# A change to a kernel

A Trainium2 kernel in raw Bass. Each change is traced through the code before it is run; then its result is given, and at the end why.

## The inputs

From the reference program:

~~~python
kernel_name = 'mk_early_fusion_d1_tok_img768_r4_2a2ab4'
~~~

The reference program's inputs, by name, type and shape:

~~~text
x: float32 [32, 3, 96, 96]
txt: float32 [32, 128, 192]
L0_tok_ln1_g: float32 [768]
L0_tok_ln1_b: float32 [768]
L0_tok_W_lin: float32 [768, 192]
L0_tok_b_lin: float32 [192]
L0_tok_ln2_g: float32 [192]
L0_tok_ln2_b: float32 [192]
L0_tok_pos_embedding: float32 [1, 37, 192]
L0_tok_cls_token: float32 [1, 1, 192]
L0_attn_Wq: float32 [192, 192]
L0_attn_bq: float32 [192]
L0_attn_Wk: float32 [192, 192]
L0_attn_bk: float32 [192]
L0_attn_Wv: float32 [192, 192]
L0_attn_bv: float32 [192]
L0_ffn_ln1_g: float32 [192]
L0_ffn_ln1_b: float32 [192]
L0_ffn_in_w: float32 [576, 192]
L0_ffn_in_b: float32 [576]
L0_ffn_out_w: float32 [192, 192]
L0_ffn_out_b: float32 [192]
L0_ffn_mlp_w1: float32 [192, 768]
L0_ffn_mlp_b1: float32 [768]
L0_ffn_mlp_w2: float32 [768, 192]
L0_ffn_mlp_b2: float32 [192]
L0_ffn_ln2_g: float32 [192]
L0_ffn_ln2_b: float32 [192]
L0_ffn_gate_w: float32 [4, 192]
L0_ffn_gate_b: float32 [4]
L0_ffn_exp_w1: float32 [4, 192, 768]
L0_ffn_exp_b1: float32 [4, 768]
L0_ffn_exp_w2: float32 [4, 768, 192]
L0_ffn_exp_b2: float32 [4, 192]
~~~

## The kernel

This version passes the check below. Parts that the changes do not touch are left out, as marked.

~~~python
from contextlib import ExitStack
import numpy as np
import concourse.bass as bass
from concourse import mybir
F32 = mybir.dt.float32
F32R = mybir.dt.float32r
ALU = mybir.AluOpType
ACT = mybir.ActivationFunctionType
AX_X = mybir.AxisListType.X
I32 = mybir.dt.int32
P = 128
B = 32
NPATCH = 36
NIMG = NPATCH + 1
NTXT = 128
S = NIMG + NTXT
SE = S + S % 2
D = 192
DA = D + 1
PD = 768
HID = 768
NH = 12
HD = D // NH
NE = 4
NF = NE + 1
PAIRS = B // 2
KP = PD // P
KH = HID // P
KD = (128, 64)
KA = (128, 65)
EPS = 1e-5
TB = 120
TG = 4
GT = TB * TG
GROUPS = B * S // GT
ROWS = B * S
# ... lines 37 to 44 stand in the diff
LIST_ROWS = NE * REGION + GT
BLOCKS = LIST_ROWS // GT
FILL = 3
assert BLOCKS % FILL == 0 and BLOCKS // FILL == PAIRS - 1
# ... lines 49 to 64 left out
        self.sem, self.eng, self.base, self.k = sem, eng, 0, 0
    def at(self, base):
        self.base, self.k = base, 0
    def link(self, ins):
        self.k += 1
        ins.then_inc(self.sem, 1)
        self.eng.wait_ge(self.sem, self.base + self.k)
# ... lines 72 to 74 left out
def build_program(nc, a, out):
    ctx = ExitStack()
    def sem(name):
# ... lines 78 to 84 stand in the diff
    PS = ctx.enter_context(nc.psum_tensor("PS", [P, 8, 512], F32))
    ident = sb(ctx, "ident", [P, P])
# ... lines 87 to 92 left out
    gwf = sb(ctx, "gwf", [P, 2, NE])
    gbb = sb(ctx, "gbb", [P, NE])
    token_id = sb(ctx, "token_id", [TB, GROUPS, TG], I32)
# ... lines 96 to 107 left out
    VL = sb(one, "VL", [P, 3, D])
    MT = sb(one, "MT", [P, 2, D])
    MI = sb(one, "MI", [P, D])
# ... lines 111 to 120 left out
    own = sb(one, "own", [P, 4])
    qb = sb(one, "qb", [P, 6])
    Q = sb(one, "Q", [P, 6, 2 * D])
    K = sb(one, "K", [P, 2, 2, NIMG + S])
    VX = sb(one, "VX", [P, 2, 2, NH, 32])
# ... lines 126 to 145 left out
        at = 0
# ... lines 147 to 157 left out
    H1 = sb(one, "H1", [P, 3, D])
# ... lines 159 to 164 left out
    two = ctx
# ... lines 166 to 175 left out
    b2r = sb(two, "b2r", [P, NF, D], F32R)
# ... lines 177 to 179 left out
    st2 = sb(two, "st2", [TB, TG, 6])
    mv2 = sb(two, "mv2", [TB, TG, 2])
    ve2 = sb(two, "ve2", [TB, TG])
    rs2 = sb(two, "rs2", [TB, TG])
    lg = sb(two, "lg", [TB, TG, NE])
# ... lines 185 to 191 left out
    gex = sb(two, "gex", [TB, TG, NE])
    den = sb(two, "den", [TB, TG])
    flag = sb(two, "flag", [TB, 4])
    nth = sb(two, "nth", [TB, TOPK])
    region = sb(two, "region", [TB, NE])
    carry = sb(two, "carry", [TB, NE])
    pos = sb(two, "pos", [TB, TG, NE])
    pick = sb(two, "pick", [TB, TG, TOPK, NE])
    dest_f = sb(two, "dest_f", [TB, TG, TOPK])
    dest = sb(two, "dest", [TB, 2, TG, TOPK], I32)
# ... lines 202 to 218 left out
    cs = sb(two, "cs", [TB, TILES, TG])
    ids = sb(two, "ids", [TB, TILES, TG], I32)
    XH = sb(two, "XH", [P, 2, GT], F32R)
    XL = sb(two, "XL", [P, 2, GT], F32R)
# ... lines 223 to 235 stand in the diff
    const_in = sem("const_in")
    ident_ready = sem("ident_ready")
# ... lines 238 to 245 left out
    dve_step = sem("dve_step")
# ... lines 247 to 264 left out
    h1_stored = sem("h1_stored")
# ... lines 266 to 293 left out
    raw_in = [sem(f"raw_in{f}") for f in range(NF)]
# ... lines 295 to 297 left out
    w2hi_ready = sem("w2hi_ready")
    w2lo_ready = sem("w2lo_ready")
# ... lines 300 to 306 stand in the diff
    zfT_ps = sem("zfT_ps")
    zf_ready = sem("zf_ready")
    gate_ps = sem("gate_ps")
    ldiff_ready = sem("ldiff_ready")
    lexp_ready = sem("lexp_ready")
    sel_ready = sem("sel_ready")
# ... lines 313 to 319 stand in the diff
    hid_ready = sem("hid_ready")
    down_ps = sem("down_ps")
    down_read = sem("down_read")
# ... lines 323 to 330 stand in the diff
    w1_in = [sem("w1_in0"), sem("w1_in1")]
    meta_ready = sem("meta_ready")
# ... lines 333 to 336 left out
    def probT_views(g):
# ... lines 338 to 340 left out
        dst = PT[:, 3 * r + c, :, :]
        if t < 2:
# ... lines 343 to 348 stand in the diff
    NCONST = 4
    NVEC = 14
    def bc(ap, n):
        return ap.rearrange("(o d) -> o d", o=1).to_broadcast([n, ap.shape[-1]])
    @block.sync
    def _(sp):
        sp.wait_ge(zeroed, 1)
        def load_patches(i):
            for b in range(2):
                sp.dma_start(XP[64 * b + 1:64 * b + NIMG, :],
                             a["patches"][bass.ds(2 * i + b, 1)].rearrange("o n d -> (o n) d")).then_inc(patches_in, 16)
        def load_text(i):
            sp.dma_start(H[:, 0:2, :], a["txt"][bass.ds(2 * i, 2)].rearrange("b p d -> p b d")).then_inc(txt_in, 16)
# ... lines 362 to 367 left out
        def store_tile(i, src, dst, done):
            sp.dma_start(dst[bass.ds(2 * i, 2), NIMG:S, :].rearrange("b p d -> p b d"), src[:, 0:2, :]).then_inc(done, 16)
            for b in range(2):
                sp.dma_start(dst[bass.ds(2 * i + b, 1), 0:NIMG, :].rearrange("o n d -> (o n) d"),
                             src[64 * b:64 * b + NIMG, 2, :]).then_inc(done, 16)
        def next_patches(i):
            sp.wait_ge(xn_ready, i)
# ... lines 375 to 381 stand in the diff
            sp.wait_ge(x1_ready, i + 1)
            store_tile(i, X1, x1d, x1_stored)
# ... lines 384 to 390 left out
        def load_raw(f):
            s = raw_in[f]
            w1 = a["mlp_w1"] if f == 0 else a["exp_w1"][f - 1]
            w2 = a["mlp_w2"] if f == 0 else a["exp_w2"][f - 1]
            sp.dma_start(rw1[:, f, 0, :], w1[0:P, :]).then_inc(s, 16)
            for r in range(2):
                sp.dma_start(rw1[64 * r:64 * r + 64, f, 1, :], w1[P:D, :]).then_inc(s, 16)
            sp.dma_start(rw2[:, f, :, :], w2.rearrange("(k p) d -> p k d", p=P)).then_inc(s, 16)
# ... lines 399 to 412 left out
        def fill(n):
            for k in range(FILL):
                to = listd[bass.ds(n * FILL * GT + k * GT, GT), :].rearrange("(a p) c -> p a c", p=TB)
                sp.dma_start(to, empty[:, :, :]).then_inc(filled, 16)
        sp.wait_ge(empty_ready, 3)
        sp.dma_start(out[ROWS:ROWS + GT, :].rearrange("(a p) d -> p a d", p=TB), empty[:, :, 0:D]).then_inc(filled, 16)
# ... lines 419 to 427 left out
        x1_store(PAIRS - 4)
        h1_store(PAIRS - 2, True)
# ... lines 430 to 436 stand in the diff
        sp.wait_ge(x1_stored, (PAIRS - 3) * 48 + 1)
        for n in range(XBUF):
            load_x(n)
        x1_store(PAIRS - 3)
# ... lines 441 to 465 stand in the diff
                         w1d[bass.ds(e, 1)].rearrange("o p h -> (o p) h")).then_inc(w1_in[at], 16)
        def load_tile(i, at):
            start = sp.value_load(plan[0:1, 1, i:i + 1], min_val=0, max_val=LIST_ROWS - GT)
# ... lines 469 to 484 stand in the diff
            sp.wait_ge(actT_ps, GROUPS + i - 1)
            sp.wait_ge(meta_ready, i - 1)
            load_tile(i, i % 2)
            sp.wait_ge(up_ps, (GROUPS + i - 1) * KH)
            load_w1(i, i % 2)
        for w in range(2):
            sp.wait_ge(added[w], 16 * TG * ((TILES + 1 - w) // 2))
        assert nvec[0] == NVEC, nvec
    @block.gpsimd
    def _(pool):
# ... lines 495 to 507 left out
        nc.gpsimd.memset(PX[:, :, :, S:NTXT + 64], 0.0).then_inc(pool_step, 1)
# ... lines 509 to 512 left out
        for half in range(2):
            own = VX[64 * half:64 * half + NIMG, 1, :, :, HD:HD + 1].rearrange("p b (g s r) e -> p (b g) s r e", s=2, r=2)
# ... lines 515 to 519 left out
        nc.gpsimd.iota(empty[:, :, D + NE].bitcast(I32), [[TB, TG]], base=ROWS, channel_multiplier=1).then_inc(empty_ready, 1)
        nc.gpsimd.iota(token_id[:, :, :], [[GT, GROUPS], [TB, TG]], base=0, channel_multiplier=1).then_inc(empty_ready, 1)
# ... lines 522 to 551 left out
        pool.wait_ge(x1_ready, PAIRS)
# ... lines 553 to 562 left out
        nc.gpsimd.memset(ZF[64:P, 1, :], 0.0).then_inc(pool_step, 1)
        pool.wait_ge(pool_step, 10)
        for e in range(NE):
            nc.gpsimd.memset(region[:, e:e + 1], float(e * REGION))
            nc.gpsimd.memset(carry[:, e:e + 1], float(e * REGION))
            nc.gpsimd.memset(expert_no[:, e:e + 1], float(e))
        for k in range(TOPK):
# ... lines 570 to 611 stand in the diff
        def copy(dst, src, scale=1.0):
            return nc.scalar.activation(dst, src, ACT.Copy, scale=scale)
# ... lines 614 to 619 left out
        def transposed(dst, bank, rows, ready):
            copy(dst[:, 0, :, :], PS[:, bank, 0:2 * D].rearrange("p (b c) -> p b c", b=2))
            copy(dst[0:rows, 1, :, :], PS[0:rows, bank + 1, 0:2 * D].rearrange("p (b c) -> p b c", b=2)).then_inc(ready, 1)
        def exps(i, u):
# ... lines 624 to 626 left out
            for c in range(3):
                for r in range(2):
                    to = r * (NTXT + 64)
# ... lines 630 to 643 left out
        def lin_y(j):
            for m in range(2):
                act.wait_ge(lin_y_ps, j * 2 + m + 1)
                copy(YB[0:KA[m], m, :, :], PS[0:KA[m], 6 + m, 0:2 * S].rearrange("p (b q) -> p b q", b=2)).then_inc(lin_y_ready, 1)
        def lin_v(j):
            act.wait_ge(lin_v_ps, j + 1)
            copy(VL[:, 0:2, :], PS[:, 6, 0:2 * D].rearrange("p (b d) -> p b d", b=2))
            copy(VL[:, 2, :], PS[:, 7, 0:D]).then_inc(lin_v_ready, 1)
        def lin_m(j):
# ... lines 653 to 655 left out
            copy(MI[:, 0:S], PS[:, 7, 0:S]).then_inc(lin_m_ready, 1)
# ... lines 657 to 660 left out
        def queries(j):
            for m, vs in ((0, (0, 2)), (0, (1, 3)), (2, (4,)), (2, (5,))):
# ... lines 663 to 665 left out
                for v in vs:
                    to = Q[:, v, :].rearrange("p (b q) -> p b q", b=2)[:, :, 0:S]
# ... lines 668 to 671 left out
        def contextsT(i, b):
# ... lines 673 to 675 left out
            copy(CT[:, 0:2, 2 * P + 64 * b:2 * P + 64 * b + NIMG], src[:, :, P:S]).then_inc(ctxT_ready, 1)
        def w1_high(f):
            if f == 0:
                act.wait_ge(v_ready, PAIRS)
                act.wait_ge(ub_ready, PAIRS)
# ... lines 681 to 739 left out
        act.wait_ge(x1_ready, PAIRS)
# ... lines 741 to 746 left out
        def gate_input(n):
            act.wait_ge(zfT_ps, n + 1)
            for k in range(2):
                last = scaled(k, ZF[0:KD[k], k, :])
            last.then_inc(zf_ready, 1)
        def row_high(i):
            at = xbuf(i)
            act.wait_ge(actT_ps, GROUPS + i + 1)
            act.wait_ge(actT_ready, GROUPS + i)
# ... lines 756 to 759 left out
        def gelu(base, m, bias):
            act.wait_ge(up_ps, base + m + 1)
            act.wait_ge(hid_ready, base + m + 1)
            nc.scalar.activation(GF[:, m % 3, :], PS[:, 2 + m % 2, 0:GT], ACT.Gelu, bias=bias, scale=1.0).then_inc(gelu_ready, 1)
        def mlp_gelus(n, ms):
            for m in ms:
                gelu(n * KH, m, b1c[:, 0, m:m + 1])
                act.wait_ge(gelu_ready, n * KH + m + 1 + 2)
# ... lines 768 to 779 stand in the diff
                    w2_high(f)
        for n in range(GROUPS):
            step(n, n % 2)
        def turn(i):
            base = (GROUPS + i + 1) * KH
            if i + 1 in (0, EARLY):
                act.wait_ge(plan_ready, 1 if i < 0 else 2)
            e = act.value_load(plan[0:1, 0, i + 1:i + 2], min_val=0, max_val=NE - 1)
            for m in range(KH):
                gelu(base, m, b1c[:, bass.ds(e + 1, 1), m:m + 1].rearrange("p a b -> p (a b)"))
                if m == KH // 2 - 1 and i < 0:
                    row_high(i + 2)
                if m == KH // 2 - 1 and i == 0:
                    gate_input(GROUPS - 1)
            if i >= 0 and i + 2 < TILES:
                row_high(i + 2)
# ... lines 796 to 798 left out
    def _(dve):
        steps = Steps(dve_step, dve)
        tt, ts, cp = nc.vector.tensor_tensor, nc.vector.tensor_scalar, nc.vector.tensor_copy
# ... lines 802 to 808 left out
        cp(fb_rep[0:64, 1, :], fb[0:64, 1:2].to_broadcast([64, P])).then_inc(setup_dve, 1)
# ... lines 810 to 813 left out
        tt(vb[:, :], vb[:, :], PS[:, 4, 0:D], ALU.add).then_inc(setup_dve, 1)
# ... lines 815 to 827 left out
        nc.vector.memset(mx[:, 0, 0:1], 0.0).then_inc(h1_stored, 1)
# ... lines 829 to 831 left out
        def stats(j, k, src, n, wide=False):
# ... lines 833 to 838 left out
            ts(ve[:, k - 1, 0:n], mv[:, k - 1, 0:n, 1], EPS, None, ALU.add).then_inc(var_ready[k - 1], 1)
# ... lines 840 to 861 left out
        def lin_out(j):
            dve.wait_ge(lin_ps, j + 1)
            dve.wait_ge(h1_stored, j * 48 + 1)
            tt(H1[:, 0:2, :], PS[:, 6:8, 0:D], H[:, 0:2, :], ALU.add)
            for b in range(2):
                rows = slice(64 * b, 64 * b + 64)
# ... lines 868 to 871 left out
        def u_stats(j, first):
            if not first:
                dve.wait_ge(ub_ready, j)
            normed(j, 4, lambda t: H1[:, t, :], lambda t: U[:, t, :], 3).then_inc(u_ready, 1)
            dve.wait_ge(u_ready, j + 1)
            stats(j, 5, lambda t: U[:, t, :], 3)
        def z_low(j):
            dve.wait_ge(zT_high, j + 1)
            tt(ZL[:, :], PS[:, 6, 0:2 * D], ZH[:, :].bitcast(F32), ALU.subtract)
            tt(ZS[64:P, :], PS[0:64, 7, 0:2 * D], ZS[0:64, :].bitcast(F32), ALU.subtract).then_inc(zT_ready, 1)
# ... lines 882 to 895 left out
        def probsT(i, *gs):
            for g in gs:
                dve.wait_ge(probT_ps, i * 18 + g + 1)
                cp(*probT_views(g)).then_inc(probT_dve_ready, 1)
        def keys(j, m):
            dve.wait_ge(qk_ps, j * 3 + (0, 3, 2)[m])
            def part(src, to, at, key, n):
# ... lines 903 to 912 left out
        def contextsT(i):
# ... lines 914 to 916 left out
            cp(CT[:, 2, 2 * P:3 * P].rearrange("p (b q) -> p b q", b=2)[:, :, 0:NIMG], src[:, :, P:S]).then_inc(ctxT2_ready, 1)
        def contexts(i):
            for t in range(3):
# ... lines 920 to 922 left out
                tt(CN[:, t, :].rearrange("p (h e) -> p h e", h=NH), src[:, :, 0:HD],
                   rec[:, t, :].unsqueeze(2).to_broadcast([P, NH, HD]), ALU.mult).then_inc(ctx_ready, 1)
        def normedT(i):
            dve.wait_ge(cnT_ps, i + 1)
            cp(CNT[:, 0, :], PS[:, 0, 0:3 * P])
            cp(CNT[:, 1, :], PS[:, 1, 0:3 * P]).then_inc(cnT_ready, 1)
        def x1_out(i):
# ... lines 930 to 933 left out
            tt(X1[:, 2, :], PS[:, 4, 0:D], UB[:, 2, :], ALU.add).then_inc(x1_ready, 1)
        def w1_low(f):
            dve.wait_ge(w1hi_ready, f + 1)
            for k in range(2):
                last = tt(w1_parts(f)[:, 2 * k + 1, :], rw1[:, f, k, :], w1_parts(f)[:, 2 * k, :].bitcast(F32), ALU.subtract)
            last.then_inc(w1lo_ready, 1)
        def w2_low(f):
            dve.wait_ge(w2hi_ready, f + 1)
            tt(w2r[:, f, :, D:2 * D], rw2[:, f, :, :], w2r[:, f, :, 0:D].bitcast(F32), ALU.subtract).then_inc(w2lo_ready, 1)
# ... lines 943 to 1004 left out
        before = steps.base + steps.k
# ... lines 1006 to 1014 left out
        def token_low(n, at):
            dve.wait_ge(actT_hi, n + 1)
            tt(XL[:, at, :], PS[:, 0, 0:GT], XH[:, at, :].bitcast(F32), ALU.subtract)
            tt(XS[64:P, at, :], PS[0:64, 1, 0:GT], XS[0:64, at, :].bitcast(F32), ALU.subtract).then_inc(actT_ready, 1)
        nc.vector.memset(mx[:, 0, 0:1], 0.0).then_inc(hid_ready, 3)
        nc.vector.memset(mx[:, 0, 1:2], 0.0).then_inc(gelu_ready, 2)
        nc.vector.memset(mx[:, 0, 2:3], 0.0).then_inc(down_read, 4)
        cp(pad[:, :], ident[:, 0:1]).then_inc(phase_done, 1)
# ... lines 1023 to 1033 left out
        def row_low(i):
# ... lines 1035 to 1037 left out
            tt(XS[64:P, at, :], ZF[0:64, 1, :], XS[0:64, at, :].bitcast(F32), ALU.subtract).then_inc(actT_ready, 1)
        def mlp_hidden(n, ms):
            for m in ms:
                dve.wait_ge(high_ready, n * KH + m + 1)
                tt(GL[0][:, m, :], GF[:, m % 3, :], GH[0][:, m, :].bitcast(F32), ALU.subtract).then_inc(hid_ready, 1)
        def row_hidden(i, at, ms):
            base = (GROUPS + i) * KH
            for m in ms:
                dve.wait_ge(gelu_ready, base + m + 1 + 2)
                steps.link(cp(GH[at][:, m, :], GF[:, m % 3, :]))
                tt(GL[at][:, m, :], GF[:, m % 3, :], GH[at][:, m, :].bitcast(F32), ALU.subtract).then_inc(hid_ready, 1)
# ... lines 1049 to 1064 stand in the diff
            for t in range(TG):
                last = nc.vector.bn_aggr(mv2[:, t, :], st2[:, t, :])
# ... lines 1067 to 1083 stand in the diff
            lj = lg[:, :, :].unsqueeze(2).to_broadcast([TB, TG, NE, NE])
            le = lg[:, :, :].unsqueeze(3).to_broadcast([TB, TG, NE, NE])
            tt(gtm[:, :, :, :], lj, le, ALU.is_gt)
            steps.link(tt(eqm[:, :, :, :], lj, le, ALU.is_equal))
            steps.link(tt(eqm[:, :, :, :], eqm[:, :, :, :],
                          tri[0:TB, :, :].unsqueeze(1).to_broadcast([TB, TG, NE, NE]), ALU.mult))
            steps.link(tt(gtm[:, :, :, :], gtm[:, :, :, :], eqm[:, :, :, :], ALU.add))
            steps.link(nc.vector.tensor_reduce(rank[:, :, :], gtm[:, :, :, :], AX_X, ALU.add))
            ts(sel[:, :], rank[:, :, :].rearrange("p t e -> p (t e)"), float(TOPK), None, ALU.is_lt).then_inc(sel_ready, 1)
# ... lines 1093 to 1109 stand in the diff
                          pos[:, :, :].unsqueeze(2).to_broadcast([TB, TG, TOPK, NE]), ALU.mult))
            steps.link(nc.vector.tensor_reduce(dest_f[:, :, :], pick[:, :, :, :], AX_X, ALU.add))
            cp(dest[:, at, :, :], dest_f[:, :, :]).then_inc(dest_ready, 1)
        def row_meta(i, at, q):
            dve.wait_ge(rows_in[at], 16 * q + 16)
            steps.link(tt(cs4[:, :, :], RT[:, at, :, D:D + NE], one_hot[:, i, :].unsqueeze(1).to_broadcast([TB, TG, NE]), ALU.mult))
            nc.vector.tensor_reduce(cs[:, i, :], cs4[:, :, :], AX_X, ALU.add)
            cp(ids[:, i, :], RT[:, at, :, D + NE].bitcast(I32)).then_inc(meta_ready, 1)
# ... lines 1118 to 1124 left out
        def assign(lo, n):
# ... lines 1126 to 1135 left out
            ts(plan[:, 1, lo:lo + n], tile_start[:, 0:n], float(LIST_ROWS - GT), None, ALU.min).then_inc(plan_ready, 1)
        def plan_early():
            tiles_of_lists(ALU.is_ge, 1)
            steps.link(nc.vector.tensor_reduce(full[:, :], ntile_gt[:, :, :], AX_X, ALU.add))
            running_sum(full)
            steps.link(ts(ntile[:, :], ahead[:, :], -1.0, None, ALU.mult))
            steps.link(ts(taken[:, :], ntile[:, :], float(EARLY), 0.0, ALU.add, ALU.max))
            tt(taken[:, :], taken[:, :], full[:, :], ALU.min)
            assign(0, EARLY)
        def plan_late():
            tiles_of_lists(ALU.is_gt, 0)
            steps.link(nc.vector.tensor_reduce(ntile[:, :], ntile_gt[:, :, :], AX_X, ALU.add))
            steps.link(tt(full[:, :], ntile[:, :], taken[:, :], ALU.subtract))
            running_sum(full)
            steps.link(tt(ntile[:, :], taken[:, :], ahead[:, :], ALU.subtract))
            assign(EARLY, TILES - EARLY)
        def step(n):
# ... lines 1153 to 1186 stand in the diff
            at, q = i % 2, i // 2
            dve.wait_ge(meta_ready, i + 1)
            if q > 0:
                dve.wait_ge(added[at], 16 * TG * q)
            for t in ts_of:
                dve.wait_ge(down_ps, (GROUPS + i) * TG + t + 1)
                w = cs[:, i, t:t + 1]
                steps.link(ts(YO[:, at, t, :], PS[0:TB, 4 + t, 0:D], w, None, ALU.mult))
                stt(YO[:, at, t, :], PS[0:TB, 4 + t, D:2 * D], w, YO[:, at, t, :], ALU.mult, ALU.add).then_inc(down_read, 1)
                dve.wait_ge(down_read, (GROUPS + i + 1) * TG + t + 1)
                cp(flag[:, t:t + 1], ident[0:TB, 0:1]).then_inc(y_ready, 1)
        def rows_next(i):
            if i < TILES:
                row_low(i)
                row_meta(i, i % 2, i // 2)
# ... lines 1202 to 1238 stand in the diff
    def _(pe):
        def mm(o, l, r, start=True, stop=True):
            return nc.tensor.matmul(o, l, r, start=start, stop=stop)
        def tr(o, x, rows=P):
            return nc.tensor.transpose(o, x, ident[0:rows, 0:rows])
# ... lines 1244 to 1275 left out
        def scores(i, u, first=False):
# ... lines 1277 to 1286 left out
            for c in range(3):
                for half in range(2):
                    rows = slice(64 * half, 64 * half + 64)
# ... lines 1290 to 1329 left out
        def lin_y(j):
            pe.wait_ge(xaT_ready, j + 1)
            for m in range(2):
                for k in range(2):
                    last = mm(PS[0:KA[m], 6 + m, 0:2 * S].rearrange("p (b q) -> p b q", b=2), AT[0:KA[k], k, P * m:P * m + KA[m]],
                              XAT[0:KA[k], k, :, 0:S], k == 0, k == 1)
                last.then_inc(lin_y_ps, 1)
        def lin_v(j):
            pe.wait_ge(lin_y_ready, j * 2 + 1)
            for b in range(2):
# ... lines 1340 to 1347 stand in the diff
            pe.wait_ge(lin_v_ready, j + 1)
            for b in range(2):
# ... lines 1350 to 1367 stand in the diff
            if patch:
                pe.wait_ge(xnT_ready, j + 2)
            transpose_set(Z, 6, KD, zT_ps)
        def split_product(o, ws, cols, weights_stay, first_of=None):
            zh, zl, zs = (cols(t) for t in (ZH, ZL, ZS))
            parts = ((ws[:, 0], zh), (ws[:, 1], zh), (ws[:, 0], zl), (ws[:, 2], zs), (ws[:, 3], zs))
# ... lines 1374 to 1494 left out
        def transpose_group(x, ps):
            for t in range(TG):
                for k in range(2):
                    last = tr(PS[0:KD[k], k, TB * t:TB * t + TB], x[:, t, P * k:P * k + KD[k]], TB)
            last.then_inc(ps, 1)
        def tokens_in(n):
            pe.wait_ge(x_in[n % XBUF], 16 * (n // XBUF) + 16)
            transpose_group(X[:, n % XBUF, :, :], actT_ps)
# ... lines 1503 to 1513 stand in the diff
                mm(o, w(0, m), xl, False, False)
                mm(o, w(1, m), xh, False, False)
                mm(o, w(2, m), xs, False, False)
                mm(o, w(3, m), xs, False, True).then_inc(up_ps, 1)
# ... lines 1518 to 1573 stand in the diff
        pe.wait_ge(w1lo_ready, 1)
        for n in range(GROUPS):
            step(n, n % 2)
        def turn(i):
            at, last = i % 2, GROUPS - 1
            if i + 1 < TILES:
# ... lines 1580 to 1590 stand in the diff
                    pe.wait_ge(plan_ready, 2)
                if i == 0:
                    pe.wait_ge(plan_ready, 1)
                    pe.wait_ge(w2lo_ready, NF)
# ... lines 1595 to 1612 stand in the diff
_RENAMED = {
    "txt": "txt", "lnp_g": "L0_tok_ln1_g", "lnp_b": "L0_tok_ln1_b", "W_lin": "L0_tok_W_lin", "b_lin": "L0_tok_b_lin",
    "ln2_g": "L0_tok_ln2_g", "ln2_b": "L0_tok_ln2_b", "pos": "L0_tok_pos_embedding", "cls": "L0_tok_cls_token",
# ... lines 1616 to 1622 left out
def attention_constants(np_, v):
# ... lines 1624 to 1634 left out
    for k in range(2):
        rows, n = slice(128 * k, 128 * k + KD[k]), KD[k]
# ... lines 1637 to 1639 left out
        for at in range(0, 128, n):
            to = slice(at, at + n)
# ... lines 1642 to 1674 left out
~~~

## The check

Each version is built for the chip and then run in the instruction-level simulator with its race detector on. The run must end, and the outputs must be finite and agree with the reference within bounds. A version can fail by a data race, a semaphore race, a deadlock, NaN or inf, wrong values, a read of memory that it has not written, or a refusal by the build. The simulator fills memory that was never written with NaN and refuses most reads of bytes that still belong to an earlier tile.

## Change 1, to the kernel above

~~~diff
--- before.py
+++ after.py
@@ -37,8 +37,9 @@
 assert GROUPS * GT == ROWS
 TOPK = 2
 RC = D + NE + 1
-XBUF = 3
-EARLY_GROUPS = GROUPS - 4
+XBUF = 4
+RBUF = 3
+EARLY_GROUPS = GROUPS - 5
 EARLY = -(-(EARLY_GROUPS * GT * TOPK - NE * (GT - 1)) // GT)
 TILES = (ROWS * TOPK) // GT + NE - 1
 REGION = ROWS
@@ -78,7 +79,7 @@
         return ctx.enter_context(nc.semaphore(name))
     def sb(stack, name, shape, dt=F32):
         return stack.enter_context(nc.sbuf_tensor(name, shape, dt))
-    h1d = nc.dram_tensor("h1_scratch", [B, S, D], F32, kind="Internal").ap()
+    h1_out = out[0:ROWS, :].rearrange("(b s) d -> b s d", s=S)
     x1d = nc.dram_tensor("x1_scratch", [B, S, D], F32, kind="Internal").ap()
     listd = nc.dram_tensor("expert_rows", [LIST_ROWS, RC], F32, kind="Internal").ap()
     w1d = nc.dram_tensor("expert_w1_parts", [NE, P, 4 * HID], F32, kind="Internal").ap()
@@ -223,13 +224,15 @@
     XS = sb(two, "XS", [P, 2, GT], F32R)
     ZF = sb(two, "ZF", [P, 2, GT])
     earlier_f = ZF[0:TB, 0, 0:TB]
-    HH = sb(two, "HH", [TB, TG, D])
-    X2 = sb(two, "X2", [TB, TG, D])
+    R0 = sb(two, "R0", [TB, TG, RC])
+    sb(two, "spare_two", [P, 2 * TG * D - TG * RC - 480])
     X = sb(two, "X", [TB, XBUF, TG, D])
     GF = sb(two, "GF", [P, 3, GT])
     GH0 = sb(two, "GH0", [P, KH, GT], F32R)
     GL0 = sb(two, "GL0", [P, KH, GT], F32R)
-    R = sb(two, "R", [TB, 2, TG, RC])
+    R1 = sb(two, "R1", [TB, TG, RC])
+    R2 = sb(two, "R2", [TB, TG, RC])
+    R = (R0, R1, R2)
     GH1 = sb(two, "GH1", [P, KH, GT], F32R)
     GL1 = sb(two, "GL1", [P, KH, GT], F32R)
     GH, GL = (GH0, GH1), (GL0, GL1)
@@ -300,7 +303,6 @@
     empty_ready = sem("empty_ready")
     filled = sem("filled")
     x_in = [sem(f"x_in{b}") for b in range(XBUF)]
-    hh_in = sem("hh_in")
     actT_ps = sem("actT_ps")
     actT_hi = sem("actT_hi")
     actT_ready = sem("actT_ready")
@@ -313,7 +315,7 @@
     prefix_ps = sem("prefix_ps")
     prefix_read_done = sem("prefix_read_done")
     dest_ready = sem("dest_ready")
-    scattered = [sem("scattered0"), sem("scattered1")]
+    scattered = [sem(f"scattered{b}") for b in range(RBUF)]
     up_ps = sem("up_ps")
     gelu_ready = sem("gelu_ready")
     high_ready = sem("high_ready")
@@ -323,8 +325,7 @@
     var2_ready = sem("var2_ready")
     rstd2_ready = sem("rstd2_ready")
     z2_ready = sem("z2_ready")
-    acc_init = sem("acc_init")
-    base_stored = sem("base_stored")
+    base_stored = [sem(f"base_stored{b}") for b in range(XBUF)]
     plan_ready = sem("plan_ready")
     rows_in = [sem("rows_in0"), sem("rows_in1")]
     w1_stored = sem("w1_stored")
@@ -343,6 +344,10 @@
             return dst[:, :, D * t:D * t + P], src.rearrange("p (h q) -> p h q", h=3)
         return dst.rearrange("p h (b q) -> p h b q", b=2)[:, :, :, P:D], src.rearrange("p (h b q) -> p h b q", h=3, b=2)
     HALF = (range(KH // 2), range(KH // 2, KH))
+    GATE_AT = 2 * D
+    PREFIX_AT = GATE_AT + TG * NE
+    def prefix_bank(n):
+        return 4 if n < GROUPS - 2 else 7
     def xbuf(i):
         return (i + 1) % 2
     block = ctx.enter_context(nc.Block())
@@ -375,7 +380,7 @@
             load_patches(i)
         def h1_store(i, more):
             sp.wait_ge(h1_ready, i + 1)
-            store_tile(i, H1, h1d, h1_stored)
+            store_tile(i, H1, h1_out, h1_stored)
             if more:
                 load_text(i + 1)
         def x1_store(i):
@@ -430,7 +435,7 @@
         fill(PAIRS - 3)
         def rows(t, n):
             return t[bass.ds(n * GT, GT), :].rearrange("(a p) d -> p a d", p=TB)
-        x1_rows, h1_rows = (t.rearrange("b s d -> (b s) d") for t in (x1d, h1d))
+        x1_rows = x1d.rearrange("b s d -> (b s) d")
         def load_x(n):
             sp.dma_start(X[:, n % XBUF, :, :], rows(x1_rows, n)).then_inc(x_in[n % XBUF], 16)
         assert XBUF * GT <= (PAIRS - 3) * 2 * S
@@ -441,25 +446,14 @@
         h1_store(PAIRS - 1, False)
         x1_store(PAIRS - 2)
         x1_store(PAIRS - 1)
-        sp.wait_ge(h1_stored, PAIRS * 48 + 1)
         sp.wait_ge(x1_stored, PAIRS * 48 + 1)
-        def load_hh(n):
-            sp.dma_start(HH[:, :, :], rows(h1_rows, n)).then_inc(hh_in, 16)
-        def step(n):
-            if n + XBUF < GROUPS:
-                sp.wait_ge(var2_ready, n + 1)
-                load_x(n + XBUF)
-            sp.wait_ge(acc_init, n + 1)
-            sp.dma_start(rows(out, n), HH[:, :, :]).then_inc(base_stored, 16)
-            sp.wait_ge(base_stored, 16 * n + 16)
-            if n + 1 < GROUPS:
-                load_hh(n + 1)
-        load_hh(0)
         for f in range(1, NF):
             sp.wait_ge(w1lo_ready, f + 1)
             sp.dma_start(w1d[f - 1], w1_parts(f).rearrange("p a h -> p (a h)").bitcast(F32)).then_inc(w1_stored, 16)
-        for n in range(GROUPS - 2):
-            step(n)
+        for n in range(XBUF, GROUPS):
+            sp.wait_ge(z2_ready, n - XBUF + 1)
+            sp.wait_ge(base_stored[n % XBUF], 16 * (n // XBUF))
+            load_x(n)
         def load_w1(i, at):
             e = sp.value_load(plan[0:1, 0, i:i + 1], min_val=0, max_val=NE - 1)
             sp.dma_start(w1r[:, 1 + at, :, :].rearrange("p a h -> p (a h)").bitcast(F32),
@@ -469,16 +463,14 @@
             sp.dma_start(RT[:, at, :, :], listd[bass.ds(start, GT), :].rearrange("(a p) c -> p a c", p=TB)).then_inc(rows_in[at], 16)
         def lists_ready(groups, plans):
             sp.wait_ge(plan_ready, plans)
-            for w in range(2):
-                sp.wait_ge(scattered[w], 16 * TG * TOPK * ((groups + 1 - w) // 2))
+            for w in range(RBUF):
+                sp.wait_ge(scattered[w], 16 * TG * TOPK * ((groups + RBUF - 1 - w) // RBUF))
         sp.wait_ge(w1_stored, 16 * NE)
         sp.wait_ge(filled, FILLED)
         lists_ready(EARLY_GROUPS, 1)
         for i in range(2):
             load_tile(i, i)
             load_w1(i, i)
-        for n in range(GROUPS - 2, GROUPS):
-            step(n)
         for i in range(2, TILES):
             if i == EARLY:
                 lists_ready(GROUPS, 2)
@@ -570,42 +562,60 @@
             last = nc.gpsimd.memset(nth[:, k:k + 1], float(k))
         nc.gpsimd.iota(plan[:, 0, :], [[1, TILES]], base=0, channel_multiplier=0)
         nc.gpsimd.iota(plan[:, 1, :], [[GT, TILES]], base=0, channel_multiplier=0).then_inc(pool_step, 1)
-        def acc(n):
-            pool.wait_ge(hh_in, n * 16 + 16)
-            nc.gpsimd.tensor_tensor(HH[:, :, :], X2[:, :, :], HH[:, :, :], ALU.add).then_inc(acc_init, 1)
+        def rows_to_out(n):
+            nc.gpsimd.dma_start(out[n * GT:n * GT + GT, :].rearrange("(a p) d -> p a d", p=TB), X[:, n % XBUF, :, :],
+                                accum_op=ALU.add).then_inc(base_stored[n % XBUF], 16)
         def lexp(n):
             pool.wait_ge(ldiff_ready, n + 1)
             nc.gpsimd.tensor_tensor(lex[:, :, :], euler[:, :, :], ldf[:, :, :], ALU.pow).then_inc(lexp_ready, 1)
-        def scatter(n, at):
-            pool.wait_ge(dest_ready, n + 1)
-            for t in range(TG):
-                for k in range(TOPK):
-                    nc.gpsimd.indirect_dma_start(
-                        listd[:, :], bass.IndirectOffsetOnAxis(ap=dest[:, at, t, k:k + 1], axis=0), R[:, at, t, :], None,
-                        bounds_check=NE * REGION - 1, oob_is_err=False).then_inc(scattered[at], 16)
-        def routed(n):
+        def scatter(n, parts=range(TG * TOPK)):
+            for part in parts:
+                t, k = part // TOPK, part % TOPK
+                if part == 0:
+                    pool.wait_ge(dest_ready, n + 1)
+                nc.gpsimd.indirect_dma_start(
+                    listd[:, :], bass.IndirectOffsetOnAxis(ap=dest[:, n % 2, t, k:k + 1], axis=0), R[n % RBUF][:, t, :], None,
+                    bounds_check=NE * REGION - 1, oob_is_err=False).then_inc(scattered[n % RBUF], 16)
+        def rstd2(n):
             pool.wait_ge(var2_ready, n + 1)
             nc.gpsimd.tensor_tensor(rs2[:, :], ve2[:, :], eps_half[0:TB, 0:TG], ALU.pow).then_inc(rstd2_ready, 1)
-            acc(n)
+        def step(n):
             if n > 0:
-                scatter(n - 1, (n - 1) % 2)
-            lexp(n)
+                rstd2(n - 1)
+                rows_to_out(n - 1)
+            if n > 2:
+                scatter(n - 3, range(4, 6))
+            if n > 1:
+                lexp(n - 2)
+            if n > 2:
+                scatter(n - 3, range(6, 8))
+            if n > 1:
+                scatter(n - 2, range(0, 4))
         pool.wait_ge(filled, FILLED)
+        pool.wait_ge(h1_stored, PAIRS * 48 + 1)
         for n in range(GROUPS):
-            routed(n)
+            step(n)
+        rstd2(GROUPS - 1)
+        rows_to_out(GROUPS - 1)
+        scatter(GROUPS - 3, range(4, 8))
+        lexp(GROUPS - 2)
         def add_tile(i):
             for t in range(TG):
                 pool.wait_ge(y_ready, i * TG + t + 1)
                 if i == 0 and t == 0:
-                    pool.wait_ge(base_stored, 16 * GROUPS)
+                    for b in range(XBUF):
+                        pool.wait_ge(base_stored[b], 16 * ((GROUPS + XBUF - 1 - b) // XBUF))
                 if i > 0 and t == 0:
                     pool.wait_ge(added[(i - 1) % 2], 16 * TG * ((i - 1) // 2 + 1))
                 nc.gpsimd.indirect_dma_start(
                     out[:, :], bass.IndirectOffsetOnAxis(ap=ids[:, i, t:t + 1], axis=0), YO[:, i % 2, t, :], None,
                     bounds_check=ROWS + GT - 1, oob_is_err=True, compute_op=ALU.add).then_inc(added[i % 2], 16)
         add_tile(0)
-        scatter(GROUPS - 1, (GROUPS - 1) % 2)
-        for i in range(1, TILES):
+        scatter(GROUPS - 2)
+        lexp(GROUPS - 1)
+        add_tile(1)
+        scatter(GROUPS - 1)
+        for i in range(2, TILES):
             add_tile(i)
     @block.scalar
     def _(act):
@@ -768,12 +778,12 @@
                 copy(GH[0][:, m, :], GF[:, m % 3, :]).then_inc(high_ready, 1)
         def step(n, at):
             mlp_gelus(n, range(KH))
-            if n > 0:
-                gate_input(n - 1)
             if n + 1 < GROUPS:
                 token_high(n + 1, 1 - at)
             else:
                 row_high(0)
+            if n > 0:
+                gate_input(n - 1)
             if n == 0:
                 w1_high(NF - 1)
                 for f in range(1, NF):
@@ -1049,16 +1059,16 @@
         def mlp_sum(n):
             for t in range(TG):
                 dve.wait_ge(down_ps, n * TG + t + 1)
-            if n > 0:
-                dve.wait_ge(acc_init, n)
-            else:
+            if n == 0:
                 dve.wait_ge(x1_stored, PAIRS * 48 + 1)
-            steps.link(tt(X2[:, :, :], PS[0:TB, 4:8, 0:D], X[:, n % XBUF, :, :], ALU.add))
-            steps.link(tt(X2[:, :, :], PS[0:TB, 4:8, D:2 * D], X2[:, :, :], ALU.add))
-            cp(flag[:, 0:1], X2[:, 0, 0:1]).then_inc(down_read, 4)
-        def mlp_stats(ts):
+                dve.wait_ge(h1_stored, PAIRS * 48 + 1)
+            x = X[:, n % XBUF, :, :]
+            steps.link(tt(x, PS[0:TB, 4:8, 0:D], x, ALU.add))
+            steps.link(tt(x, PS[0:TB, 4:8, D:2 * D], x, ALU.add))
+            cp(flag[:, 0:1], X[:, n % XBUF, 0, 0:1]).then_inc(down_read, 4)
+        def mlp_stats(n, ts):
             for t in ts:
-                last = nc.vector.bn_stats(st2[:, t, :], X2[:, t, :])
+                last = nc.vector.bn_stats(st2[:, t, :], X[:, n % XBUF, t, :])
             steps.link(last)
         def mlp_moments():
             nc.vector.memset(pad[:, 0:1], 0.0)
@@ -1067,17 +1077,17 @@
             steps.link(last)
             ts(ve2[:, :], mv2[:, :, 1], EPS, None, ALU.add).then_inc(var2_ready, 1)
         def x2_normed(n):
-            at, q = n % 2, n // 2
+            to, q = R[n % RBUF], n // RBUF
             dve.wait_ge(rstd2_ready, n + 1)
             if q > 0:
-                dve.wait_ge(scattered[at], 16 * TG * TOPK * q)
+                dve.wait_ge(scattered[n % RBUF], 16 * TG * TOPK * q)
             for t in range(TG):
-                last = ts(R[:, at, t, 0:D], X2[:, t, :], mv2[:, t, 0:1], rs2[:, t:t + 1], ALU.subtract, ALU.mult)
+                last = ts(to[:, t, 0:D], X[:, n % XBUF, t, :], mv2[:, t, 0:1], rs2[:, t:t + 1], ALU.subtract, ALU.mult)
             last.then_inc(z2_ready, 1)
-            cp(R[:, at, :, D + NE].bitcast(I32), token_id[:, n, :])
+            cp(to[:, :, D + NE].bitcast(I32), token_id[:, n, :])
         def routing(n):
             dve.wait_ge(gate_ps, n + 1)
-            steps.link(tt(lg[:, :, :], PS[0:TB, 2, GT:GT + TG * NE].rearrange("p (t e) -> p t e", t=TG),
+            steps.link(tt(lg[:, :, :], PS[0:TB, 7, GATE_AT:GATE_AT + TG * NE].rearrange("p (t e) -> p t e", t=TG),
                           gbb[0:TB, :].unsqueeze(1).to_broadcast([TB, TG, NE]), ALU.add))
             steps.link(nc.vector.tensor_reduce(top[:, :], lg[:, :, :], AX_X, ALU.max))
             tt(ldf[:, :, :], lg[:, :, :], top[:, :].unsqueeze(2).to_broadcast([TB, TG, NE]), ALU.subtract).then_inc(ldiff_ready, 1)
@@ -1093,17 +1103,17 @@
             tt(pick[:, :, :, :], rank[:, :, :].unsqueeze(2).to_broadcast([TB, TG, TOPK, NE]),
                nth[:, :].unsqueeze(1).unsqueeze(3).to_broadcast([TB, TG, TOPK, NE]), ALU.is_equal)
         def weights(n):
-            at = n % 2
             dve.wait_ge(lexp_ready, n + 1)
             steps.link(stt(gex[:, :, :], rank[:, :, :], float(TOPK), lex[:, :, :], ALU.is_lt, ALU.mult))
             steps.link(nc.vector.tensor_reduce(den[:, :], gex[:, :, :], AX_X, ALU.add))
             steps.link(nc.vector.reciprocal(den[:, :], den[:, :]))
-            tt(R[:, at, :, D:D + NE], gex[:, :, :], den[:, :].unsqueeze(2).to_broadcast([TB, TG, NE]), ALU.mult)
+            tt(R[n % RBUF][:, :, D:D + NE], gex[:, :, :], den[:, :].unsqueeze(2).to_broadcast([TB, TG, NE]), ALU.mult)
         def prefix_read(n):
             dve.wait_ge(prefix_ps, n + 1)
-            steps.link(tt(pos[:, :, :], PS[0:TB, 3, GT:GT + TG * NE].rearrange("p (t e) -> p t e", t=TG),
+            o = PS[0:TB, prefix_bank(n), PREFIX_AT:PREFIX_AT + TG * NE + NE]
+            steps.link(tt(pos[:, :, :], o[:, 0:TG * NE].rearrange("p (t e) -> p t e", t=TG),
                           carry[:, :].unsqueeze(1).to_broadcast([TB, TG, NE]), ALU.add))
-            tt(carry[:, :], carry[:, :], PS[0:TB, 3, GT + TG * NE:GT + TG * NE + NE], ALU.add).then_inc(prefix_read_done, 1)
+            tt(carry[:, :], carry[:, :], o[:, TG * NE:TG * NE + NE], ALU.add).then_inc(prefix_read_done, 1)
         def positions(n):
             at = n % 2
             steps.link(tt(pick[:, :, :, :], pick[:, :, :, :],
@@ -1153,34 +1163,33 @@
             later = n > 0
             if later:
                 mlp_sum(n - 1)
-                mlp_stats((0, 1))
+                mlp_stats(n - 1, (0, 1))
             mlp_hidden(n, (0,))
             if later:
-                mlp_stats((2, 3))
+                mlp_stats(n - 1, (2, 3))
             mlp_hidden(n, (1,))
             if later:
                 mlp_moments()
-            mlp_hidden(n, range(2, KH))
+            mlp_hidden(n, (2, 3))
             if later:
                 x2_normed(n - 1)
-            else:
-                w1_low(NF - 1)
-            if n > 1:
-                weights(n - 2)
-                positions(n - 2)
-            if n - 2 == EARLY_GROUPS - 1:
-                plan_early()
-            if 1 <= n < NF:
-                w2_low(n)
-            if later:
-                routing(n - 1)
+            mlp_hidden(n, (4, 5))
             if n + 1 < GROUPS:
                 token_low(n + 1, (n + 1) % 2)
             else:
                 row_low(0)
                 row_meta(0, 0, 0)
-            if later:
-                prefix_read(n - 1)
+            if n == 0:
+                w1_low(NF - 1)
+            if 1 <= n < NF:
+                w2_low(n)
+            if n - 3 == EARLY_GROUPS - 1:
+                plan_early()
+            if n > 1:
+                routing(n - 2)
+                weights(n - 2)
+                prefix_read(n - 2)
+                positions(n - 2)
         for n in range(GROUPS):
             step(n)
         def row_out(i, ts_of):
@@ -1202,37 +1211,33 @@
         def turn_before_first():
             n = GROUPS - 1
             mlp_sum(n)
-            mlp_stats((0, 1))
+            mlp_stats(n, (0, 1))
             row_hidden(0, 0, (0,))
-            mlp_stats((2, 3))
+            mlp_stats(n, (2, 3))
             row_hidden(0, 0, (1,))
             mlp_moments()
             row_hidden(0, 0, (2, 3))
             rows_next(1)
             row_hidden(0, 0, (4, 5))
             x2_normed(n)
-            weights(n - 1)
-            positions(n - 1)
-        def first_turn():
-            n = GROUPS - 1
-            row_hidden(1, 1, range(KH))
-            routing(n)
-            row_out(0, (0, 1))
-            rows_next(2)
-            prefix_read(n)
-            row_out(0, (2, 3))
-            weights(n)
-            positions(n)
+            routing(n - 1)
         def turn(i):
+            n = GROUPS - 2 + i
             if i + 1 < TILES:
                 row_hidden(i + 1, (i + 1) % 2, range(KH))
             row_out(i, (0, 1))
             rows_next(i + 2)
             row_out(i, (2, 3))
-            if i == 1:
+            if i < 2:
+                weights(n)
+                prefix_read(n)
+                positions(n)
+            if i == 0:
+                routing(n + 1)
+            if i == 2:
                 plan_late()
         turn_before_first()
-        first_turn()
+        turn(0)
         for i in range(1, TILES):
             turn(i)
     @block.tensor
@@ -1340,8 +1345,8 @@
                 for k in range(2):
                     mm(PS[:, 6, b * D:(b + 1) * D], XAT[0:KA[k], k, b, 0:P], wva[0:KA[k], k, :], k == 0, k == 1)
             pe.wait_ge(lin_y_ready, j * 2 + 2)
-            for b in range(2):
-                for k in range(2):
+            for k in range(2):
+                for b in range(2):
                     last = mm(PS[64 * b:64 * b + 64, 7, 0:D], XAT[0:KA[k], k, b, P:D], wva[0:KA[k], k, :], k == 0, k == 1)
             last.then_inc(lin_v_ps, 1)
         def lin_m(j):
@@ -1350,18 +1355,24 @@
                 for k in range(2):
                     last = mm(PS[:, 6, b * S:(b + 1) * S], XAT[0:KA[k], k, b, 0:P], YB[0:KA[k], k, b, :], k == 0, k == 1)
             last.then_inc(lin_m_ps, 1)
-            for b in range(2):
-                for k in range(2):
+            for k in range(2):
+                for b in range(2):
                     last = mm(PS[64 * b:64 * b + 64, 7, 0:S], XAT[0:KA[k], k, b, P:D], YB[0:KA[k], k, b, :], k == 0, k == 1)
             last.then_inc(lin_m_ps, 1)
         def lin_tokens(j, b):
             if b == 0:
                 pe.wait_ge(lin_m_ready, j + 1)
-            image = slice(64 * b, 64 * b + NIMG)
-            for o, q in ((PS[:, 6 + b, 0:D], slice(0, P)), (PS[64 * b:64 * b + 64, 6 + b, D:2 * D], slice(P, D))):
-                mm(o, MT[:, b, q], VL[:, b, :], True, False)
-                last = mm(o, MI[image, q], VL[image, 2, :], False, True)
+            o, q = PS[:, 6 + b, 0:D], slice(0, P)
+            mm(o, MT[:, b, q], VL[:, b, :], True, False)
+            mm(o, MI[64 * b:64 * b + NIMG, q], VL[64 * b:64 * b + NIMG, 2, :], False, True)
             if b == 1:
+                q = slice(P, D)
+                image_out = [PS[64 * c:64 * c + 64, 6 + c, D:2 * D] for c in range(2)]
+                for c in range(2):
+                    mm(image_out[c], MT[:, c, q], VL[:, c, :], True, False)
+                for c in range(2):
+                    own = slice(64 * c, 64 * c + NIMG)
+                    last = mm(image_out[c], MI[own, q], VL[own, 2, :], False, True)
                 last.then_inc(lin_ps, 1)
         def z_T(j, patch):
             pe.wait_ge(z_ready, j + 1)
@@ -1503,11 +1514,9 @@
         def rows_T(i):
             pe.wait_ge(rows_in[i % 2], 16 * (i // 2) + 16)
             transpose_group(RT[:, i % 2, :, :], actT_ps)
-        def up(s, at, w, ms, routed=0):
+        def up(s, at, w, ms):
             xh, xl, xs = XH[:, at, :], XL[:, at, :], XS[:, at, :]
             for m in ms:
-                if routed and m < 2:
-                    pe.wait_ge((ldiff_ready, prefix_read_done)[m], routed)
                 o = PS[:, 2 + m % 2, 0:GT]
                 pe.wait_ge(gelu_ready, s * KH + m + 1)
                 mm(o, w(0, m), xh, True, False)
@@ -1518,56 +1527,63 @@
         def down(s, gh, gl, w, bias, ts):
             for t in ts:
                 bank = PS[0:TB, 4 + t, :]
-                if t == 0:
-                    pe.wait_ge(hid_ready, s * KH + KH + 3)
                 pe.wait_ge(down_read, s * TG + t + 1)
                 for k in range(KH):
+                    if t == 0:
+                        pe.wait_ge(hid_ready, s * KH + k + 1 + 3)
                     mm(bank[:, 0:2 * D], gh[:, k, TB * t:TB * t + TB], w(k, 2 * D), k == 0, False)
                     mm(bank[:, 0:D], gl[:, k, TB * t:TB * t + TB], w(k, D), False, False)
                 mm(bank[:, 0:D], ones[:, :], bias, False, True).then_inc(down_ps, 1)
         def gate(n, s):
             pe.wait_ge(zf_ready, n + 1)
-            pe.wait_ge(gelu_ready, s * KH + KH - 1 + 2)
+            pe.wait_ge(down_read, s * TG + 3 + 1)
+            if n > 0:
+                pe.wait_ge(ldiff_ready, n)
             for t in range(TG):
+                o = PS[0:TB, 7, GATE_AT + NE * t:GATE_AT + NE * t + NE]
                 for k in range(2):
-                    last = mm(PS[0:TB, 2, GT + NE * t:GT + NE * t + NE], ZF[:, k, TB * t:TB * t + TB], gwf[:, k, :], k == 0, k == 1)
+                    last = mm(o, ZF[:, k, TB * t:TB * t + TB], gwf[:, k, :], k == 0, k == 1)
             last.then_inc(gate_ps, 1)
         def prefix(n, s):
             pe.wait_ge(sel_ready, n + 1)
-            pe.wait_ge(gelu_ready, s * KH + KH + 2)
-            o, w = PS[0:TB, 3, GT:GT + TG * NE], TG * NE
+            pe.wait_ge(down_read, s * TG + 3 + 1)
+            if n > 0:
+                pe.wait_ge(prefix_read_done, n)
+            o, w = PS[0:TB, prefix_bank(n), PREFIX_AT:PREFIX_AT + TG * NE], TG * NE
             mm(o, earlier[:, :], sel[:, :], True, False)
             for d in range(1, TG):
                 mm(o[:, NE * d:w], ones[0:TB, :], sel[:, 0:w - NE * d], False, d == TG - 1)
-            o = PS[0:TB, 3, GT + w:GT + w + NE]
+            o = PS[0:TB, prefix_bank(n), PREFIX_AT + w:PREFIX_AT + w + NE]
             for t in range(TG):
                 last = mm(o, ones[0:TB, :], sel[:, NE * t:NE * t + NE], t == 0, t == TG - 1)
             last.then_inc(prefix_ps, 1)
         mlp_w1 = lambda part, m: w1r[:, 0, part, P * m:P * m + P]
         mlp_w2 = lambda k, n: w2r[:, 0, k, 0:n]
-        def gated_T(n, at):
+        def gated_T(n):
             pe.wait_ge(z2_ready, n + 1)
-            transpose_group(R[:, at, :, :], zfT_ps)
+            pe.wait_ge(actT_ready, n + 3)
+            transpose_group(R[n % RBUF], zfT_ps)
         def step(n, at):
             later = n > 0
             pe.wait_ge(actT_ready, n + 1)
-            up(n, at, mlp_w1, range(KH), max(n - 1, 0))
+            up(n, at, mlp_w1, range(KH))
             if n == 0:
                 pe.wait_ge(w2lo_ready, 1)
                 pe.wait_ge(pool_step, 11)
-            down(n, GH[0], GL[0], mlp_w2, b2r[:, 0, :], (0,))
-            if later:
-                gated_T(n - 1, 1 - at)
-            down(n, GH[0], GL[0], mlp_w2, b2r[:, 0, :], (1,))
-            if later:
-                gate(n - 1, n)
             if n + 1 < GROUPS:
                 tokens_in(n + 1)
             else:
                 rows_T(0)
+            if n > 2:
+                pe.wait_ge(prefix_read_done, n - 2)
+            down(n, GH[0], GL[0], mlp_w2, b2r[:, 0, :], (0, 1))
+            if later:
+                gated_T(n - 1)
             down(n, GH[0], GL[0], mlp_w2, b2r[:, 0, :], (2,))
             if later:
-                prefix(n - 1, n)
+                gate(n - 1, n)
+            if n > 1:
+                prefix(n - 2, n)
             down(n, GH[0], GL[0], mlp_w2, b2r[:, 0, :], (3,))
         tokens_in(0)
         pe.wait_ge(phase_done, 3)
@@ -1580,11 +1596,11 @@
                 w1 = lambda part, m: w1r[:, 2 - at, part, P * m:P * m + P]
                 pe.wait_ge(w1_in[1 - at], 16 * ((i + 1) // 2) + 16)
                 pe.wait_ge(actT_ready, GROUPS + i + 2)
-                up(GROUPS + i + 1, xbuf(i + 1), w1, HALF[0], (GROUPS - 1, 0, GROUPS)[i + 1] if i < 2 else 0)
+                up(GROUPS + i + 1, xbuf(i + 1), w1, HALF[0])
                 if i < 0:
                     rows_T(1)
                 if i == 0:
-                    gated_T(last, last % 2)
+                    gated_T(last)
                 up(GROUPS + i + 1, xbuf(i + 1), w1, HALF[1])
             if i >= 0:
                 if i == EARLY:
@@ -1595,18 +1611,21 @@
                 e = pe.value_load(plan[0:1, 0, i:i + 1], min_val=0, max_val=NE - 1)
                 w2 = lambda k, n: w2r[:, bass.ds(e + 1, 1), k, 0:n].rearrange("p o c -> p (o c)")
                 b2 = b2r[:, bass.ds(e + 1, 1), :].rearrange("p o c -> p (o c)")
-                if i > 0:
-                    if i + 2 < TILES:
-                        rows_T(i + 2)
-                    down(GROUPS + i, GH[at], GL[at], w2, b2, range(TG))
-                else:
-                    down(GROUPS, GH[0], GL[0], w2, b2, (0,))
-                    gate(last, GROUPS + 1)
-                    down(GROUPS, GH[0], GL[0], w2, b2, (1,))
+                if 0 < i < TILES - 2:
+                    rows_T(i + 2)
+                if i == 0:
+                    pe.wait_ge(prefix_read_done, GROUPS - 2)
+                down(GROUPS + i, GH[at], GL[at], w2, b2, (0, 1, 2))
+                if i == 0:
+                    gate(last, GROUPS)
                     rows_T(2)
-                    down(GROUPS, GH[0], GL[0], w2, b2, (2,))
-                    prefix(last, GROUPS + 1)
-                    down(GROUPS, GH[0], GL[0], w2, b2, (3,))
+                if i < 2:
+                    prefix(last - 1 + i, GROUPS + i)
+                if i == 1:
+                    pe.wait_ge(ldiff_ready, GROUPS)
+                if i == 2:
+                    pe.wait_ge(prefix_read_done, GROUPS)
+                down(GROUPS + i, GH[at], GL[at], w2, b2, (3,))
         for i in range(-1, TILES):
             turn(i)
     ctx.close()
~~~

### Trace

1. Diff in order.
 - Constants: XBUF 4, RBUF 3, EARLY_GROUPS = 11-5 = 6.
 - `h1d` goes; h1 is stored straight into `out[0:ROWS]`.
 - HH and X2 go. R becomes R0/R1/R2, and `spare_two` is added.
 - Semaphores: `hh_in` and `acc_init` go; `scattered` x3, `base_stored` x4.
 - Gate moves to bank 7, cols 384-399. Prefix moves to cols 400-419 of bank 4, or bank 7 for n>=9.
 - SP drops its step loop; X reloads wait on `z2_ready` and `base_stored`.
 - Pool: accumulating DMA X to out, and split scatters.
 - ACT: `gate_input` goes after `token_high`/`row_high`.
 - DVE: `mlp_sum` works in place in X; routing runs one step later.
 - PE: interleaved lin groups, `hid_ready` waited per k, new gate/prefix places.

2. Space. HH+X2 took 1536 floats. R0 (788) + spare (1536-788-480 = 268) takes 1056, so X starts about 480 floats lower. X grows by 768; R1+R2 equal the old R. By these sizes alone, net growth is 288 floats, 1152 B per partition. Which attention buffers lie under the lower X start is in left-out lines, and the total cannot be formed.

3. R0 lies where HH began. HH was loaded only after `h1_stored` and `x1_stored` at PAIRS*48+1. Its first new writer is `x2_normed(0)`, after `mlp_sum(0)`, which now waits on both. The removed SP wait is replaced.

4. X slots. `load_x(4)` waits `z2_ready` 1 and `base_stored[0]` 16, so the normaliser and the output DMA of group 0 have finished with slot 0. `load_x(10)` waits `z2_ready` 7 and `base_stored[2]` 32, i.e. groups 2 and 6. Each `base_stored[b]` has one DMA in flight. PE's read of X precedes the `down_ps` that `mlp_sum` waits on.

5. Does `rows_to_out(n)` read X early? It has no wait of its own, but `rstd2(n)` before it waits `var2_ready` n+1, after both linked X writes. Its destination holds h1: Pool waits `h1_stored` PAIRS*48+1. The Trainium skill ties accumulating DMAs to GpSimd, which is the issuer, and asks for earlier DMAs to be waited on. `add_tile(0)` waits `base_stored` of 3,3,3,2 DMAs, totalling 11. Closed.

6. Bank 7, middle step n=5. Gate(4) waits `down_read` 24 (`mlp_sum(4)` done) and `ldiff_ready` 4, so routing(3) has read. Routing(4) is in DVE step 6 after `mlp_sum(5)`, which waited all four `down_ps`; down t=3 of step 5 is therefore over. No overlap.

7. Bank 4. Prefix(3) in PE step 5 follows down t=0 and waits `prefix_read_done` 3. DVE reads it in step 5 while PE goes on to bank 7. PE step 6 waits `prefix_read_done` 4 before down t=0. The last bank-4 prefix is prefix(8) in step 10; turn 0 waits `prefix_read_done` 9.

8. Tail in bank 7. Turn 0 issues gate(10), prefix(9), then down t=3. DVE reads both results only after `row_out(0,(2,3))`. Turn 1 prefix(10) waits `sel_ready` 11 and `prefix_read_done` 10. Its result is read in DVE turn 1, after `row_out(1,(2,3))`, and PE turn 2 waits `prefix_read_done` 11 before down t=3. Every start flag there follows closed groups; it clears bits, not data, per the Trainium skill's PSUM rules.

9. Banks 0/1 and ZF. Does `gate_input(9)` overwrite the rows ZF holds for `row_low(0)`? It needs `zfT_ps` 10, hence `gated_T(9)`, which waits `actT_ready` 12 = 11 tokens plus `row_low(0)`. `gated_T(10)` waits 13, which includes `row_low(1)`. `rows_T(2)` follows gate(10), whose `zf_ready` 11 proves banks 0/1 were read. `row_high(2)` needs `rows_T(2)`, so gate has finished with ZF.

10. Interleaved lin groups. In `lin_v`/`lin_m` b=0 and b=1 write partitions 0-63 and 64-127, different quadrants. `image_out` uses banks 6 and 7. A start flag in one group cannot clear the other's bits.

11. Deadlock, n=5. Pool: rstd2(4), rows_to_out(4), scatter(2) parts 4-5, lexp(3), scatter(2) parts 6-7, scatter(3) first half. DVE: x2_normed(4) waits scatter(1), finished in Pool step 4; routing(3) waits gate(3) of PE step 4; weights(3) waits lexp(3); prefix_read(3) waits PE's prefix(3), whose gate(4) needs only z2 and routing(3). No cycle. Tail: lexp(9) after routing(9); scatter(9) after `row_out(0)` and positions(9); lexp(10) after routing(10); add_tile(1) needs `row_out(1)`, which precedes weights(10). It drains.

12. R and counts. `x2_normed(n)` waits all eight DMAs of scatter(n-3). `lists_ready(6)` counts 2,2,2; `lists_ready(11)` counts 4,4,3. Slot k's next scatter follows its x2_normed, so early increments cannot fill a count. EARLY = ceil(3844/480) = 9, an integer bound on full tiles. `plan_early` runs at n=8 after prefix_read(5): groups 0-5, matching 6.

13. `dest` has two slots. positions(n) rewrites what scatter(n-2) indexes with. Up to n=9, x2_normed(n+1) runs first and waits scatter(n-2). For n=10 there is no x2_normed(11): is scatter(8) known finished? No DVE wait names its completion.

14. Following that: weights(10) waits `lexp_ready` 11, and Pool runs lexp(10) after every scatter(8) instruction. The Trainium skill says Q7 cores compute the descriptors for GpSimd DMAs, and a compute instruction completes only when all eight cores have done their share. The cores that read the indices must reach lexp(10) after building scatter(8). So the index read precedes positions(10), though not through a DMA semaphore. Row data in R[2] is not rewritten after group 8. This holds if the check places the index read at descriptor generation; the doubt stays.

15. Weighing. PSUM, X, R, ZF and the output accumulation close on printed waits. The riskiest access is the last rewrite of `dest`, ordered by `dve.wait_ge(lexp_ready, n + 1)` through Pool's order; next is the unprinted layout under X. A pass is expected, with a data race the main alternative.

Verdict before the run: it passes the check (chance of passing: 62 in 100).

### Result

The version failed with a data race.

~~~text
RaceCondition: Single-core race (core 0)
WRITE(dest) without proper synchronization with prior op READ(dest) that updates scattered2 to 336, but this WRITE only waited on scattered2 >= 320.
Prior Instruction I-1462 :  PL DMACopy out=[dt.float32@expert_rows_set:[[197, 21600], [1, 197]]] in=[dt.float32@R2_set+394:[[788, 120], [1, 197]], dt.int32@dest_set+4:[[16, 120], [1, 1]], R[Pool_val_21119_1460]] queue=qPoolDynamic mode=Copy oob_is_err=False cce_op=AluOpType.bypass single_packet=False ant_dge_precooked=False  update:S[scattered2]+=16
Current Instruction I-6450 : DVE TensorCopy wait:S[dve_step]>=496 out=[dt.int32@dest_set:[[16, 120], [1, 8]]] in=[dt.float32@dest_f_set:[[8, 120], [1, 8]]]  update:S[dest_ready]++1
~~~

## Trying a fix

Step 13 found this missing wait. The prior op is scatter(8) part 4: `dest_set+4`, `R2_set+394`, scattered2 256 + 5 * 16 = 336. The current write is positions(10). Step 14's argument through `lexp_ready` is no DMA completion; positions(10) needs scattered2 at 384.

~~~diff
--- before.py
+++ after.py
@@ -1120,4 +1120,6 @@
                           pos[:, :, :].unsqueeze(2).to_broadcast([TB, TG, TOPK, NE]), ALU.mult))
             steps.link(nc.vector.tensor_reduce(dest_f[:, :, :], pick[:, :, :, :], AX_X, ALU.add))
+            if n == GROUPS - 1:
+                dve.wait_ge(scattered[(n - 2) % RBUF], 16 * TG * TOPK * ((n - 2) // RBUF + 1))
             cp(dest[:, at, :, :], dest_f[:, :, :]).then_inc(dest_ready, 1)
         def row_meta(i, at, q):
~~~

The last positions call now waits for `scattered[2]` at 128 * 3 = 384, so all eight index reads of scatter(8) are over. Pool issues them before lexp(9) and needs nothing from positions(10), so no cycle forms. For n up to 9, x2_normed(n+1) already waits for scatter(n-2). No later increment reaches this semaphore. What remains is a second fault that the first hid, in unprinted lines or in the numerical comparison. Chance of passing: 87 in 100.

The patched version passed the check.

The run confirms that the wait for all of `scatter(8)` cures the race, and that nothing hidden behind it fails this check; the patched version was not run on a chip. The guard acts in `positions(10)` alone, so the three-slot ring stays whole. It holds the last `dest` rewrite, and what follows it on the Vector engine, until the scatters of group 8 have finished. The printed waits show no second place to mend.

## Why change 1 failed

The message bears on one rule: an indirect DMA counts as reading its offsets until a wait on a DMA completion or an explicit Pool drain covers it, and a later compute instruction on Pool does not end that read. No printed wait names 320 on `scattered2`. The likely cover for the first four DMAs of `scatter(8)` is `rows_to_out(10)`, issued after them on the same queue and waited for in `add_tile(0)`, before `lexp(10)`. Parts 4 to 7 are issued after it, and nothing that `positions(10)` waited for covers them. Before the change R and `dest` both had two slots, so the wait in `x2_normed(10)` covered `scatter(8)`; with `RBUF = 3` it covers `scatter(7)`. Chip harm is unclear: the Trainium skill gives descriptor generation to Q7 cores.

The trace in hindsight. Step 14 went wrong. Step 13 had found the exact pair and answered that "No DVE wait names its completion". Step 14 then closed it with "So the index read precedes positions(10), though not through a DMA semaphore". It assumed that the offsets are read only while descriptors are built, and that the completion of `lexp(10)` shows this is over. The Trainium skill's DMA page names the completion semaphore as the ordering an author has.

The printed code showed the gap: `dest[:, n % 2, ...]` has two slots, while the only DVE waits on scatters use `n % RBUF` with three. In the failing version `lexp_ready` counts a Pool compute instruction, and SP alone waits for `scattered[2]` at 384. Step 14 itself noted "the doubt stays", yet step 15 forecast a pass.

Step 11's "needs only z2 and routing(3)" leaves out the waits of `gate(4)` on `zf_ready` and `down_read`; neither closes a cycle. Steps 4, 7 and 12 hold on the waits and counts recomputed.

To carry over. When a ring is lengthened, check every other buffer whose reuse was protected by that ring's wait, here the two-slot `dest` behind the wait for R, and run the tail, where the next iteration's wait no longer comes. Count an indirect DMA's offsets as being read until a wait on a DMA completion or an explicit Pool drain covers it, most plainly a wait for its own semaphore's full count; a later compute instruction on the issuing engine does not show it for this checker.
